# A change to a kernel

A Trainium2 kernel in raw Bass. Each change is traced through the code before it is run; then its result is given, and at the end why.

## The inputs

From the reference program:

~~~python
kernel_name = 'mk_macaron_d1_jaxref_r8_652b7c'
~~~

The reference program's inputs, by name, type and shape:

~~~text
L0_attn_x: float32 [2, 512, 512]
L0_attn_Wq: float32 [4096, 512]
L0_attn_Wk: float32 [1024, 512]
L0_attn_Wv: float32 [1024, 512]
L0_attn_Wo: float32 [512, 4096]
L0_attn_q_norm_w: float32 [128]
L0_attn_k_norm_w: float32 [128]
L0_ffn_gate_w: float32 [1792, 512]
L0_ffn_gate_su: float32 [1792, 4]
L0_ffn_gate_sv: float32 [4, 512]
L0_ffn_up_w: float32 [1792, 512]
L0_ffn_up_su: float32 [1792, 4]
L0_ffn_up_sv: float32 [4, 512]
L0_ffn_down_w: float32 [512, 1792]
L0_ffn_down_su: float32 [512, 4]
L0_ffn_down_sv: float32 [4, 1792]
~~~

## The kernel

This version passes the check below. Parts that the changes do not touch are left out, as marked.

~~~python
import itertools
from collections import namedtuple
from contextlib import ExitStack
import numpy as np
import concourse.bass as bass
from concourse import mybir
F32, F32R, I32 = mybir.dt.float32, mybir.dt.float32r, mybir.dt.int32
ALU = mybir.AluOpType
ACT = mybir.ActivationFunctionType
AX = mybir.AxisListType
P = 128
BANKS = 8
B, S, DM = 2, 512, 512
KC = DM // P
TB = S // P
H, HKV, HD = 32, 8, 128
G = H // HKV
# ... lines 18 to 27 left out
MASKED = -1e30
# ... lines 29 to 32 left out
COLS = dict(gu0=2 * DM, gu1=2 * DM, down=CH * DM)
START = dict(gu0=0, gu1=2 * DM, down=4 * DM)
# ... lines 35 to 56 left out
def build(nc, scaled, x_between, x, ffn_w, ffn_fac, ffn_fix, factor_lo, w_qkv, w_o, norm_w, out):
# ... lines 58 to 60 left out
    with ExitStack() as ctx:
        def sb(name, shape, dt=F32, stack=ctx):
            return stack.enter_context(nc.sbuf_tensor(name, [P, *shape], dt))
        def semaphore(name):
            return ctx.enter_context(nc.semaphore(name))
        full = [semaphore(f"full{i}") for i in range(BANKS)]
        evac = [semaphore(f"evac{i}") for i in range(BANKS)]
        banks = [ctx.enter_context(nc.psum_tensor(f"bank{i}", [P, 512], F32)) for i in range(BANKS)]
# ... lines 69 to 76 left out
        xn_hi, d_hi_done, kT_hi_done, qT_hi_done, probT_hi_done, oT_hi_done = (
            semaphore(f"{n}_hi_done") for n in ("xn", "d", "kT", "qT", "probT", "oT"))
# ... lines 79 to 91 left out
        xr, token_sums = [], []
        for u in range(PAIRS):
            with ExitStack() as before:
                xr += [sb(f"x_rows{2 * u + n}", [DM], F32, before) for n in range(2)]
                if u == 0:
                    fix_all = sb("fix", [2 * DM], F32R, before)
                elif u == 1:
                    fac_raw = {k: sb(f"fac_raw_{k}", [2 * P], F32, before)[0:STACK, :] for k in KINDS}
                elif u == 2:
                    fac_all = {k: sb(f"fac_{k}", [2 * P], F32R, before) for k in KINDS}
            sum_h = sb(f"sum_h{u}", [4, 2 * P], F32R)
            with ExitStack() as before:
                sum_f = sb(f"sum{u}", [4, 2 * P], F32, before)
            token_sums.append((sum_f, sum_h, sb(f"sum_l{u}", [4, 2 * P], F32R)))
        xnT_hi, xnT_lo = sb("xnT_hi", [KC, B * S], F32R), sb("xnT_lo", [KC, B * S], F32R)
        xn = sb("xn", [TB, DM])
        ident = sb("ident", [P])
        norm_ws, w_product, q_scale = sb("norm_ws", [2]), sb("w_product", [1]), sb("q_scale", [HKV])
        stats, mv = sb("stats", [B * TB, 6]), sb("mv", [B * TB, 2])
        ROOTS = 2 * (G + 1)
        row_roots = tuple(sb(f"row_root_{n}", [ROOTS]) for n in "myab")
        ln_roots = tuple(sb(f"ln_root_{n}", [TB]) for n in "myab")
        row_root, ln_root = row_roots[1][:, :].rearrange("p (u h) -> p u h", u=2), ln_roots[1]
        bias = sb("bias", [G, S])
        fac, fix = {k: t[0:STACK, :] for k, t in fac_all.items()}, fix_all[0:STACK, :]
        lo_rows = sb("lo_rows", [2])[0:STACK, :]
        LEFT, RIGHT = lo_rows[:, 0:1], lo_rows[:, 1:2]
        def weight_room(name, stack=ctx):
            return (sb(f"raw_{name}", [FFN_W], F32, stack), sb(f"w_h_{name}", [FFN_W], F32R, stack),
                    sb(f"w_l_{name}", [FFN_W], F32R, stack))
        def more_room(p, stack):
            return (sb(f"mixed{p}", [4, BLOCK], F32, stack), sb(f"mixed_h{p}", [3, BLOCK], F32R, stack),
                    sb(f"mixed_l{p}", [3, BLOCK], F32R, stack), sb(f"part{p}", [3, 2, S], F32, stack))
        def mix_room(p, stack):
            rounded = sb(f"mix_h{p}", [4, 2, S], F32R, stack)
            with ExitStack() as before:
                mix = sb(f"mix{p}", [4, 2, S], F32, before)
            return rounded, sb(f"mix_l{p}", [4, 2, S], F32R, stack), mix
        def gated_room(p, stack):
            return (sb(f"silu{p}", [CH, S], F32, stack), sb(f"d{p}", [CH, S], F32, stack),
                    sb(f"d_hi{p}", [CH, B, S], F32R, stack), sb(f"d_lo{p}", [CH, B, S], F32R, stack))
        with ExitStack() as first:
            mix_0 = mix_room(0, first)
        late_room = weight_room("late")
        with ExitStack() as first:
            early_room = weight_room("early", first)
            more_0 = more_room(0, first)
            distance = sb("distance", [S], I32, first)
            gated_0 = gated_room(0, first)
        fix_raw = more_0[3][:, 0, :, :].rearrange("p g c -> p (g c)")[0:STACK, :]
        with ExitStack() as last:
            d_hi_1, d_lo_1 = sb("d_hi1", [CH, B, S], F32R, last), sb("d_lo1", [CH, B, S], F32R, last)
            silu_1, d_1 = sb("silu1", [CH, S], F32, last), sb("d1", [CH, S], F32, last)
            sb("rows_end", [3 * 2 * 2 * HALF + 2 * (G + 1) * HD + LEAD * (G + 2) * HD - 2 * CH * B * S - 2 * CH * S], F32, last)
            mix_1, more_1 = mix_room(1, last), more_room(1, last)
        gated = [gated_0, (silu_1, d_1, d_hi_1, d_lo_1)]
        mixes, more = [mix_0, mix_1], [more_0, more_1]
        ahead_h, ahead_l = sb("ahead_h", [3, 2 * HALF], F32R), sb("ahead_l", [3, 2 * HALF], F32R)
        square = sb("square", [2, G + 1, HD])
# ... lines 151 to 157 stand in the diff
        oT_h, oT_l = sb("oT_h", [G, P], F32R), sb("oT_l", [G, P], F32R)
        x_ring = sb("x_ring", [2, DM])
        sums = sb("sums", [2, G + 1])
        neg_top, total, inverse = (sb(n, [G]) for n in ("neg_top", "total", "inverse"))
        whole = bias[:, :, :].rearrange("p g c -> p (g c)").rearrange("p (k c) -> p k c", k=KC)
        room = [early_room, late_room]
        qkv_raw = {name: late_room[0][:, n * 2 * HALF:(n + 1) * 2 * HALF] for n, name in enumerate(("b11", "b12", "b21", "b22"))}
        o_raw = late_room[0][:, 0:G * DM].rearrange("p (k c) -> p k c", k=G)
        qkv_h, qkv_l = ([part[:, k * 2 * HALF:(k + 1) * 2 * HALF] for k in range(4)] + [more[:, k, :] for k in range(3)]
                        for part, more in zip(late_room[1:], (ahead_h, ahead_l)))
        xn_flat = xn[:, :, :].rearrange("p t c -> p (t c)")
        qkv_raw.update(t1=xn_flat[:, 0:2 * HALF], t2=xn_flat[:, 2 * HALF:4 * HALF], t3=qkv_raw["b12"], t4=xn_flat[:, 2 * HALF:4 * HALF])
        pair_whole = [xn_flat[:, n * KC * 2 * P:(n + 1) * KC * 2 * P].rearrange("p (k c) -> p k c", k=KC) for n in range(2)]
        def unit(n):
            g, bi = divmod(n, B * TB)
            return g, *divmod(bi, TB)
        def seven(p, s):
            return s not in PLAIN[p]
        def gate_nth(p, s, c, b):
            return (p * STEPS + s) * CH * B + (GATED.index((c, b)) if seven(p, s) else b * CH + c)
        SCALES = [(0, kind) for kind in KINDS] + [(1, kind) for kind in KINDS] + [(2, "gu0"), (2, "gu1")]
        for s in range(2, STEPS - 1):
            SCALES += [(s + 1, "gu0"), (s + 1, "gu1"), (s, "down")]
        SCALES.append((STEPS - 1, "down"))
        SPLITS = []
        for p in range(2):
            SPLITS += [(p, 0, block) for block in (*A, "d0", "d1")] + [(p, 1, "a11"), (p, 1, "a12")]
            for s in range(1, STEPS):
                downs = [(p, s, "d0"), (p, s, "d1")]
                if not seven(p, s):
                    SPLITS += downs
                    continue
                SPLITS += [(p, s, block) for block in (("s1", "s2", "s3", "a22", "s4") if s == 1 else ("a22", "s2", "s1", "s3", "s4"))]
                after = [(p, s + 1, "a11"), (p, s + 1, "a12")] if s + 1 < STEPS else []
                SPLITS += downs + after if s == 1 else after + downs
                if after and not seven(p, s + 1):
                    SPLITS += [(p, s + 1, "a21"), (p, s + 1, "a22")]
        def split_nth(p, s, block):
            return SPLITS.index((p, s, block))
        def kind_of(block):
            return "down" if block[0] == "d" else "gu0" if block in ("a11", "a12") else "gu1"
        def place(p, block):
            raw, h, l = room[p]
            mixed, mixed_h, mixed_l, _ = more[p]
            if block[0] in "ad":
                at = ("a11", "a12", "a21", "a22", "d0", "d1").index(block)
                return tuple(t[:, at * BLOCK:(at + 1) * BLOCK] for t in (raw, h, l))
            m = int(block[1]) - 1
            if block == "s3":
                return mixed[:, m, :], *place(p, "a21")[1:]
            at = ("s1", "s2", "s4").index(block)
            return mixed[:, m, :], mixed_h[:, at, :], mixed_l[:, at, :]
        def sevens(p, s):
            return sum(seven(*at) for at in itertools.product(range(2), range(STEPS)) if at <= (p, s))
        def xn_nth(L, b, t):
            return (L * B + b) * TB + t
        XN_DVE = [(L, b, t) for L, b in ((0, 0), (0, 1), (1, 0), (1, 1), (2, 1)) for t in range(TB)]
        XN_POOL = [(2, 0, t) for t in range(TB)]
        LN_ORDER = [(0, 0, 0), (0, 1, 0), (1, 0, 0), (1, 1, 0), (2, 0, 0), (2, 1, 0)]
# ... lines 217 to 240 left out
        results = {}
        def tensor_program():
            made, taken, rotation = [0] * BANKS, [0] * BANKS, [range(BANKS)]
            def result(*key, bank=None):
                if bank is None:
                    bank = min(rotation[0], key=lambda i: taken[i])
                made[bank] += 1
                taken[bank] = len(results) + 1
                r = results[key] = Result(bank, made[bank])
                if r.nth > 1:
                    pe.wait_ge(evac[r.bank], r.nth - 1)
                return r, banks[r.bank]
            def matmul3(bank, left, right, first, last, more=False):
                (lh, ll), (rh, rl) = left, right
                pe.matmul(bank, lh, rh, start=first, stop=False, skip_group_check=more)
                pe.matmul(bank, lh, rl, start=False, stop=False, skip_group_check=more)
                return pe.matmul(bank, ll, rh, start=False, stop=last, skip_group_check=more)
            def scale_weights(s, kind):
# ... lines 259 to 261 left out
                for half in range(2):
                    r, bank = result("scale", s, kind, half)
# ... lines 264 to 266 left out
                    else:
                        for n in range(KC // 2):
                            k = half * (KC // 2) + n
                            last = pe.matmul(bank[:, n * 2 * P:(n + 1) * 2 * P], fix_all[:, k * P:(k + 1) * P], fac_all[kind][:, :],
                                             start=True, stop=True, skip_group_check=True)
                    last.then_inc(full[r.bank], 1)
            def turn_normed(L, b, blocks=range(TB)):
                for t in blocks:
# ... lines 275 to 278 left out
                    r, bank = result("xn", L, b, t)
# ... lines 280 to 282 left out
            def gate_up(p, s, c, b, halves=(0, 1)):
# ... lines 284 to 287 left out
                for half in halves:
                    r, bank = result("gate_up", p, s, c, b, half)
                    for k in range(KC):
                        w = START[KINDS[c]] + (2 * k + half) * P
                        w = slice(w, w + P)
                        tokens = slice(b * S, (b + 1) * S)
# ... lines 294 to 296 left out
            def first_gate_up(p):
                _, w_h, w_l = room[p]
                two = [result("gate_up", p, 0, 0, 0, half) for half in range(2)]
                pe.wait_ge(ffn_hi, split_nth(p, 0, "a12") + 1)
                pe.wait_ge(xn_hi, xn_nth(2 * p, 0, TB - 1) + 1)
                for part, (w_part, t_part) in enumerate(((w_h, xnT_hi), (w_h, xnT_lo), (w_l, xnT_hi))):
# ... lines 303 to 307 left out
                    for half, (r, bank) in enumerate(two):
                        for k in range(KC):
                            w = START["gu0"] + (2 * k + half) * P
                            last = pe.matmul(bank[:, :], w_part[:, w:w + P], t_part[:, k, 0:S],
# ... lines 312 to 314 left out
            def down(p, s, b, blocks=range(TB)):
# ... lines 316 to 318 left out
                for t in blocks:
                    r, bank = result("down", p, s, b, t)
# ... lines 321 to 334 left out
            def product(p, s, m):
# ... lines 336 to 342 left out
                else:
                    k, b = 2 * (int(tokens[1]) - 1), int(tokens[2]) - 1
                    t_h, t_l = (t[:, k:k + 2, b * S:(b + 1) * S] for t in (xnT_hi, xnT_lo))
                for half in range(2):
                    bank = {"x": None, "y": Y_BANKS[half], "z": Z_BANKS[half]}[sum_in]
                    r, bank = result("product", p, s, m, half, bank=bank)
# ... lines 349 to 406 left out
                    down(p, STEPS - 1, 0)
                else:
                    down(p, STEPS - 1, 0)
                    down(p, STEPS - 1, 1)
            def from_ffn_to_attention():
                gate_up(0, STEPS - 1, 0, 1, (1,))
                gate_up(0, STEPS - 1, 1, 1)
                turn_normed(1, 0)
                down(0, STEPS - 1, 1)
                for n in range(LEAD):
                    project(n, "left")
                    project(n, "right")
                    if n == 1:
                        turn_normed(1, 1, (0, 1))
                turn_rows(0)
                turn_normed(1, 1, (2, 3))
            def project(n, part):
                g, b, t = unit(n)
                if g == 0:
                    turned = results["xn", 1, b, t]
                    pe.wait_ge(evac[turned.bank], turned.nth)
                tokens = slice(b * S + t * P, b * S + (t + 1) * P)
                r, bank = result(part, n)
                for k in range(KC):
                    block = ("b1" if k < 2 else "b2") + ("1" if part == "left" else "2")
                    if n % (B * TB) == 0 and k % 2 == 0:
                        pe.wait_ge(qkv_lo, qkv_nth(g, block) + 1)
                    w_h, w_l = (w[:, k % 2 * HALF:(k % 2 + 1) * HALF] for w in qkv_place(g, block))
                    last = matmul3(bank[:, 0:HALF], (xnT_hi[:, k, tokens], xnT_lo[:, k, tokens]), (w_h, w_l), k == 0, k == KC - 1)
                last.then_inc(full[r.bank], 1)
            def product_qkv(n, m):
                g, b, t = unit(n)
                left, block = SEVEN_QKV[m]
                if n % (B * TB) == 0:
                    pe.wait_ge(qkv_lo, qkv_nth(g, block) + 1)
                if left[0] == "s":
                    u = n // 2 % PAIRS
                    if g == SEVEN_FROM:
                        pe.wait_ge(token_sums_lo, u + 1)
                    at = int(left[1]) - 1
                    tokens = [[part[:, at, k * P:(k + 1) * P] for part in token_sums[u][1:]] for k in range(2)]
                else:
                    start = b * S + (t + int(left[1]) - 1) * P
                    tokens = [[part[:, 2 * (int(left[2]) - 1) + k, start:start + P] for part in (xnT_hi, xnT_lo)] for k in range(2)]
                r, bank = result("seven", n, m, bank=None if m in (2, 5) else results["seven", n, 5].bank if m == 3 else 0)
                w_h, w_l = qkv_place(g, block)
                for k in range(2):
                    w = slice(k * HALF, (k + 1) * HALF)
                    last = matmul3(bank[:, 0:HALF], tokens[k], (w_h[:, w], w_l[:, w]), k == 0 and m in (1, 2, 5), k == 1, True)
                last.then_inc(full[r.bank], 1)
            def turn_rows(n):
                pe.wait_ge(rows_normed, n + 1)
                r, bank = result("turn_q", n)
                for h in range(G):
                    last = pe.transpose(bank[:, h * P:(h + 1) * P], rows[:, n % LEAD, h, :], ident[:, :])
                last.then_inc(full[r.bank], 1)
                r, bank = result("turn_k", n)
                pe.transpose(bank[:, 0:P], rows[:, n % LEAD, G, :], ident[:, :]).then_inc(full[r.bank], 1)
            def scores(n):
                keys = (unit(n)[2] + 1) * P
# ... lines 467 to 472 stand in the diff
                    last.then_inc(full[r.bank], 1)
            def turn_probabilities(n):
                for j in range(unit(n)[2] + 1):
                    r, bank = result("turn_prob", n, j)
                    for h in range(G):
                        if j == 0:
                            pe.wait_ge(prob_done, n * G + h + 1)
                        last = pe.transpose(bank[:, h * P:(h + 1) * P], prob[:, h, j * P:(j + 1) * P], ident[:, :])
                    last.then_inc(full[r.bank], 1)
            def weigh_values(n):
                _, b, i = unit(n)
                if paired(n):
                    pe.wait_ge(v_lo_done, n - FIRST_PAIRED + 1)
                else:
                    values = results["right", n]
                    pe.wait_ge(evac[values.bank], values.nth)
                r, bank = result("values", n)
                turned = [p_part[:, j, :, :].rearrange("p h q -> p (h q)") for j in range(i + 1) for p_part in (probT_h, probT_l)]
                for j in range(i + 1):
                    pe.wait_ge(probT_hi_done, probT_nth(n, j) + 1)
                    pe.matmul(bank[:, :], v_h[:, b, j, :], turned[2 * j], start=j == 0, stop=False)
                    pe.matmul(bank[:, :], v_l[:, b, j, :], turned[2 * j], start=False, stop=False)
                for j in range(i + 1):
                    r_turned = results["turn_prob", n, j]
                    pe.wait_ge(evac[r_turned.bank], r_turned.nth)
                    last = pe.matmul(bank[:, :], v_h[:, b, j, :], turned[2 * j + 1], start=False, stop=j == i)
                last.then_inc(full[r.bank], 1)
            def project_out(n):
                g = unit(n)[0]
                weighed = results["values", n]
                pe.wait_ge(evac[weighed.bank], weighed.nth)
                r, bank = result("out", n)
                for h in range(G):
                    if n % (B * TB) == 0:
                        pe.wait_ge(o_lo, g * G + h + 1)
                    last = matmul3(bank[:, :], (oT_h[:, h, :], oT_l[:, h, :]), (o_h[:, h, :], o_l[:, h, :]), h == 0, h == G - 1)
                last.then_inc(full[r.bank], 1)
            def slot(n):
                ahead = n + LEAD
                first, second = paired(ahead) and n % 2 == 0, paired(ahead) and n % 2 == 1
                if ahead == FIRST_PAIRED:
                    rotation[0] = range(1, BANKS)
                scores(n)
                if n:
                    weigh_values(n - 1)
                if first:
                    product_qkv(ahead, 1)
                    product_qkv(ahead, 2)
                elif second:
                    product_qkv(ahead - 1, 5)
                    product_qkv(ahead - 1, 7)
                elif ahead < UNITS:
                    project(ahead, "left")
                if n + 1 < UNITS:
                    turn_rows(n + 1)
                if ahead < FIRST_PAIRED:
                    project(ahead, "right")
                if n == UNITS - 1:
                    turn_normed(2, 0)
                if n:
                    project_out(n - 1)
                if first:
# ... lines 535 to 564 left out
        def scalar_program():
# ... lines 566 to 599 left out
            def turn_normed(L, b, blocks=range(TB)):
                for t in blocks:
                    r = results["xn", L, b, t]
                    cols = slice(b * S + t * P, b * S + (t + 1) * P)
                    act.wait_ge(full[r.bank], r.nth)
                    turned = banks[r.bank][:, :].rearrange("p (k c) -> p k c", k=KC)
                    if b and L != 1:
                        act.copy(whole[:, :, t * P:(t + 1) * P], turned)
                    act.copy(xnT_hi[:, :, cols], turned).then_inc(xn_hi, 1)
# ... lines 609 to 611 left out
            def gate(p, s, c, b):
# ... lines 613 to 615 left out
                act.activation(silu[:, c, :], banks[r.bank][:, :], ACT.Silu).then_inc(evac[r.bank], 1)
# ... lines 617 to 621 left out
            def partial_sum(p, s, m, half):
                r = results["product", p, s, m, half]
                act.wait_ge(full[r.bank], r.nth)
                act.copy(more[p][3][:, (1, 6, 7).index(m), half, :], banks[r.bank][:, :]).then_inc(evac[r.bank], 1)
            def silu_of(p, s, c, b):
                silu, _, _, _ = gated[p]
                at = GATED.index((c, b))
                if (c, b) == (1, 0):
                    r = results["product", p, s, 4, 0]
                    act.wait_ge(full[r.bank], r.nth)
                    act.activation(silu[:, at % 2, :], banks[r.bank][:, :], ACT.Silu).then_inc(evac[r.bank], 1)
# ... lines 633 to 746 left out
                    else:
                        act.wait_ge(w_in["qkv"], 16 * (g + 1))
                    before = [(g0, b0) for g0 in range(g) for b0, at in QKV_BLOCKS[g0].items() if at == QKV_BLOCKS[g][block]]
                    if before:
                        r = last_with(*before[-1])
                        act.wait_ge(full[r.bank], r.nth)
                    act.copy(qkv_place(g, block)[0], qkv_raw[block]).then_inc(qkv_hi, 1)
            def token_sums_round(u):
                act.wait_ge(x_kept, 16 * B * TB)
                act.wait_ge(token_sums_done, 4 * (u + 1))
                act.copy(token_sums[u][1][:, :, :], token_sums[u][0][:, :, :]).then_inc(token_sums_hi, 1)
            def split_o(g, chunks):
                act.wait_ge(w_in["o"], 16 * (g + 1))
                if g:
                    r = results["out", g * B * TB - 1]
                    act.wait_ge(full[r.bank], r.nth)
                for k in chunks:
                    act.copy(o_h[:, k, :], o_raw[:, k, :]).then_inc(o_hi, 1)
            def project_left(n):
                r = results["left", n]
                act.wait_ge(full[r.bank], r.nth)
                act.copy(rows[:, n % LEAD, 0:LEFT_HEADS, :],
                         banks[r.bank][:, 0:HALF].rearrange("p (h d) -> p h d", h=LEFT_HEADS)).then_inc(evac[r.bank], 1)
            def project_right(n):
                _, b, t = unit(n)
                r = results["right", n]
                act.wait_ge(full[r.bank], r.nth)
                keys_end = HALF - HD
                act.copy(rows[:, n % LEAD, LEFT_HEADS:G + 1, :],
                         banks[r.bank][:, 0:keys_end].rearrange("p (h d) -> p h d", h=G + 1 - LEFT_HEADS)).then_inc(rows_copied, 1)
                act.copy(v_h[:, b, t, :], banks[r.bank][:, keys_end:HALF]).then_inc(v_hi_done, 1)
            def take_sum(n, m):
                r = results["seven", n, m]
                act.wait_ge(full[r.bank], r.nth)
                heads = slice(0, LEFT_HEADS) if m == 1 else slice(LEFT_HEADS, G + 2)
                act.copy(rows[:, (n + (m == 7)) % LEAD, heads, :],
                         banks[r.bank][:, 0:HALF].rearrange("p (h d) -> p h d", h=LEFT_HEADS)).then_inc(evac[r.bank], 1)
            def take_left(n):
                r = results["seven", n, 4]
                act.wait_ge(full[r.bank], r.nth)
                act.copy(rows[:, (n + 1) % LEAD, 0:LEFT_HEADS, :],
                         banks[r.bank][:, 0:HALF].rearrange("p (h d) -> p h d", h=LEFT_HEADS)).then_inc(evac[r.bank], 1)
            def values_hi(n):
                for u, m in ((n, 3), (n + 1, 5)):
                    _, b, t = unit(u)
                    r = results["seven", n, m]
                    act.wait_ge(evac[r.bank], r.nth)
                    act.copy(v_h[:, b, t, :], rows[:, u % LEAD, G + 1, :]).then_inc(v_hi_done, 1)
            def turn_rows(n):
                g, _, t = unit(n)
                if n % (B * TB) == 0:
                    act.wait_ge(q_scale_done, 1 + g + 1)
                r = results["turn_q", n]
                act.wait_ge(full[r.bank], r.nth)
                act.activation(qT_h[:, :, :], banks[r.bank][:, :].rearrange("p (h q) -> p h q", h=G), ACT.Copy,
                               scale=q_scale[:, g:g + 1]).then_inc(qT_hi_done, 1)
                r = results["turn_k", n]
                act.wait_ge(full[r.bank], r.nth)
                act.copy(kT_h[:, t * P:(t + 1) * P], banks[r.bank][:, 0:P]).then_inc(kT_hi_done, 1)
# ... lines 806 to 812 stand in the diff
                    if h == G - 1:
                        last.then_inc(exp_done, 1)
            def probabilities(n):
                keys = (unit(n)[2] + 1) * P
                act.wait_ge(inverse_done, n + 1)
                for h in range(G):
                    p = prob[:, h, 0:keys]
                    act.activation(p, p, ACT.Copy, scale=inverse[:, h:h + 1]).then_inc(prob_done, 1)
            def turn_probabilities(n, blocks=None):
                for j in blocks or range(unit(n)[2] + 1):
                    r = results["turn_prob", n, j]
                    act.wait_ge(full[r.bank], r.nth)
                    act.copy(probT_h[:, j, :, :], banks[r.bank][:, :].rearrange("p (h q) -> p h q", h=G)).then_inc(probT_hi_done, 1)
            def weigh_values(n):
                r = results["values", n]
                act.wait_ge(full[r.bank], r.nth)
                act.copy(oT_h[:, :, :], banks[r.bank][:, :].rearrange("p (h q) -> p h q", h=G)).then_inc(oT_hi_done, 1)
            def slot(n):
                g, at = divmod(n, B * TB)
                soon = G // 2 if unit(n)[2] == 1 else G if unit(n)[2] == 0 or n + LEAD < UNITS else G - 1
                exponentials(n, range(soon))
                if n:
                    weigh_values(n - 1)
                exponentials(n, range(soon, G))
                probabilities(n)
                ahead = n + LEAD
                if ahead < FIRST_PAIRED:
                    project_left(ahead)
                elif ahead < UNITS:
                    take_sum(ahead, 1) if n % 2 == 0 else take_sum(ahead - 1, 7)
                if n + 1 < UNITS:
                    turn_rows(n + 1)
                if n % 2 == 0 and paired(n + 2):
                    values_hi(n + 2)
                if ahead < FIRST_PAIRED:
                    project_right(ahead)
                elif ahead >= UNITS and n < UNITS - 1:
                    split(1, 0, *(("a11", "a12"), ("a21", "a22"), ("d0", "d1"))[ahead - UNITS])
                splits = QKV_WHEN[g + 1 >= SEVEN_FROM].get(at, ()) if g < HKV - 1 else ()
                behind = g + 1 == SEVEN_FROM and at == 3
                if not behind:
                    split_qkv(g + 1, *splits)
                if 0 <= n - LEAD - 1 < PAIRS:
                    token_sums_round(n - LEAD - 1)
                if at == 0:
                    split_o(g, (0, 1))
                if paired(ahead):
                    take_sum(ahead, 6) if n % 2 == 0 else take_left(ahead - 1)
                if n == UNITS - 1:
                    turn_normed(2, 0, (0, 1))
                turn_probabilities(n)
                if n == UNITS - 1:
                    turn_normed(2, 0, (2, 3))
                if at == 0:
                    split_o(g, (2, 3))
                if behind:
                    split_qkv(g + 1, *splits)
            load_first()
            act.wait_ge(fix_in, 32)
# ... lines 872 to 895 left out
        def vector_program():
            done = [0]
            def own_step(instruction):
                instruction.then_inc(own, 1)
                done[0] += 1
            def own_wait():
                if done[0]:
                    dve.wait_ge(own, done[0])
            def inverse_root(tiles, mean_square, eps, cols, scale=1.0):
                m, y, a, b = (t[:, cols] for t in tiles)
                own_wait()
                yield own_step(dve.tensor_scalar(m, mean_square, scale, eps, ALU.mult, ALU.add))
                own_wait()
                yield own_step(dve.tensor_scalar(y.bitcast(I32), m.bitcast(I32), -0.5, ROOT_MAGIC, ALU.mult, ALU.add))
                for newton in range(NEWTONS):
                    own_wait()
                    yield own_step(dve.scalar_tensor_tensor(a, y, -0.5, y, ALU.mult, ALU.mult))
                    own_wait()
                    yield own_step(dve.tensor_tensor(b, a, m, ALU.mult))
                    own_wait()
                    last = dve.scalar_tensor_tensor(y, b, 1.5, y, ALU.add, ALU.mult)
                    yield own_step(last) if newton < NEWTONS - 1 else last
            def statistics(t):
                own_step(dve.bn_stats(stats[:, t, :], xr[t][:, :]))
            def normal_roots(L, b, blocks=range(TB)):
                own_wait()
                for t in blocks:
                    last = dve.bn_aggr(mv[:, b * TB + t, :], stats[:, b * TB + t, :])
                own_step(last)
# ... lines 925 to 938 left out
            def scale_weights(s, kind):
                raw = early_room[0]
                dve.wait_ge(w_in[kind], 16 * (s + 1))
                for half in range(2):
                    r = results["scale", s, kind, half]
                    cols = slice(START[kind] + half * DM, START[kind] + (half + 1) * DM)
                    dve.wait_ge(full[r.bank], r.nth)
                    dve.tensor_tensor(raw[:, cols], banks[r.bank][:, :], raw[:, cols], ALU.mult).then_inc(evac[r.bank], 1)
            def turn_normed(L, b, blocks=range(TB)):
                for t in blocks:
                    r = results["xn", L, b, t]
                    cols = slice(b * S + t * P, b * S + (t + 1) * P)
                    dve.wait_ge(xn_hi, xn_nth(L, b, t) + 1)
                    dve.tensor_tensor(xnT_lo[:, :, cols], banks[r.bank][:, :].rearrange("p (k c) -> p k c", k=KC),
                                      xnT_hi[:, :, cols].bitcast(F32), ALU.subtract).then_inc(evac[r.bank], 1)
# ... lines 954 to 956 left out
            def gated_up(p, s, c, b):
# ... lines 958 to 961 left out
                dve.tensor_tensor(d[:, c, :], banks[up.bank][:, :], silu[:, c, :], ALU.mult).then_inc(evac[up.bank], 1)
# ... lines 963 to 966 left out
            def down(p, s, b, blocks=range(TB)):
                for t in blocks:
# ... lines 969 to 971 left out
                    dve.scalar_tensor_tensor(row, banks[r.bank][:, :], 0.5, row, ALU.mult, ALU.add).then_inc(evac[r.bank], 1)
# ... lines 973 to 975 left out
            def add_up(p, s, c, b, half):
# ... lines 977 to 985 left out
                dve.tensor_tensor((d if half else silu)[:, at % 2, :], banks[r.bank][:, :],
                                  more[p][3][:, (1, 6, 7).index(before), half, :], ALU.add).then_inc(evac[r.bank], 1)
            def gated_product(p, s, c, b):
                silu, d, _, _ = gated[p]
                at = GATED.index((c, b))
                if (c, b) == (1, 0):
# ... lines 992 to 995 left out
                    dve.tensor_tensor(d[:, at % 2, :], banks[up.bank][:, :], silu[:, at % 2, :], ALU.mult).then_inc(evac[up.bank], 1)
# ... lines 997 to 1091 left out
                    product_lo(p, STEPS - 2, 0, 1)
                    down(p, STEPS - 2, 0)
                    gate_up(p, STEPS - 1, 0, 0)
                    down(p, STEPS - 2, 1)
                    scale_weights(STEPS - 1, "down")
                    gate_up(p, STEPS - 1, 1, 0)
                    down(p, STEPS - 1, 0)
                else:
                    added_product(p, STEPS - 1, 0, 1)
                    product_lo(p, STEPS - 1, 0, 1)
                    down(p, STEPS - 1, 0)
                    down(p, STEPS - 1, 1)
            def from_ffn_to_attention():
                normal_roots(1, 0)
                gate_up(0, STEPS - 1, 0, 1)
                normalize(1, 0)
                gate_up(0, STEPS - 1, 1, 1)
                turn_normed(1, 0)
                down(0, STEPS - 1, 1)
                normal_roots(1, 1)
                values_lo(0)
                normalize(1, 1)
                values_lo(1)
                turn_normed(1, 1, (0, 1))
                sum_squares(0)
                sum_squares(1)
                pair_roots(0)
                values_lo(2)
                sum_squares(2)
                values_lo(3)
                dve.wait_ge(q_scale_done, 1 + HKV)
                dve.wait_ge(bias_done, 1 + 2 * G)
                turn_rows(0)
                turn_normed(1, 1, (2, 3))
            def values_lo(n):
                _, b, t = unit(n)
                r = results["right", n]
                dve.wait_ge(v_hi_done, n + 1)
                dve.tensor_tensor(v_l[:, b, t, :], banks[r.bank][:, HALF - HD:HALF], v_h[:, b, t, :].bitcast(F32),
                                  ALU.subtract).then_inc(evac[r.bank], 1)
            def sum_squares(n):
                dve.wait_ge(squares_done, n + 1)
                dve.tensor_reduce(sums[:, n % 2, :], square[:, n % 2, :, :], AX.X, ALU.add).then_inc(sums_done, 1)
            def pair_roots(n):
                dve.wait_ge(sums_done, n + 2)
                dve.wait_ge(rows_normed, n)
                for last in inverse_root(row_roots, sums[:, :, :].rearrange("p u h -> p (u h)"), RMS_EPS, slice(0, ROOTS), 1.0 / HD):
                    pass
                last.then_inc(root_done, 1)
            def turn_rows(n):
                g, _, t = unit(n)
                r = results["turn_q", n]
                dve.wait_ge(qT_hi_done, n + 1)
                dve.scalar_tensor_tensor(qT_l[:, :, :], banks[r.bank][:, :].rearrange("p (h q) -> p h q", h=G), q_scale[:, g:g + 1],
                                         qT_h[:, :, :].bitcast(F32), ALU.mult, ALU.subtract).then_inc(evac[r.bank], 1)
                r = results["turn_k", n]
                cols = slice(t * P, (t + 1) * P)
                dve.wait_ge(kT_hi_done, n + 1)
                dve.tensor_tensor(kT_l[:, cols], banks[r.bank][:, 0:P], kT_h[:, cols].bitcast(F32), ALU.subtract).then_inc(evac[r.bank], 1)
# ... lines 1151 to 1156 stand in the diff
                    dve.tensor_tensor_reduce(prob[:, h, 0:keys], banks[r.bank][:, 0:keys], bias[:, h, S - keys:S],
                                             -(2.0 ** -g), -MASKED, ALU.add, ALU.min, neg_top[:, h:h + 1]).then_inc(evac[r.bank], 1)
            def invert_sums(n):
                dve.wait_ge(exp_done, n + 1)
                dve.reciprocal(inverse[:, :], total[:, :]).then_inc(inverse_done, 1)
            def turn_probabilities(n):
                for j in range(unit(n)[2] + 1):
                    r = results["turn_prob", n, j]
                    dve.wait_ge(probT_hi_done, probT_nth(n, j) + 1)
                    dve.tensor_tensor(probT_l[:, j, :, :], banks[r.bank][:, :].rearrange("p (h q) -> p h q", h=G),
                                      probT_h[:, j, :, :].bitcast(F32), ALU.subtract).then_inc(evac[r.bank], 1)
            def weigh_values(n):
                r = results["values", n]
                dve.wait_ge(oT_hi_done, n + 1)
                dve.tensor_tensor(oT_l[:, :, :], banks[r.bank][:, :].rearrange("p (h q) -> p h q", h=G), oT_h[:, :, :].bitcast(F32),
                                  ALU.subtract).then_inc(evac[r.bank], 1)
            def project_out(n):
                g, b, t = unit(n)
                r = results["out", n]
                row = x_ring[:, n % 2, :]
                dve.wait_ge(ring_in[n % 2], 16 * (n // 2 + 1))
                dve.wait_ge(full[r.bank], r.nth)
                dve.tensor_tensor(row if g < HKV - 1 else xr[b * TB + t][:, :], banks[r.bank][:, :], row, ALU.add).then_inc(evac[r.bank], 1)
            def add_products(n, m):
                r, taken = results["seven", n, m], results["seven", n, {2: 1, 5: 7, 3: 6}[m]]
                heads = slice(0, LEFT_HEADS) if m == 2 else slice(LEFT_HEADS, G + 2)
                row = rows[:, (n + (m == 5)) % LEAD, heads, :]
                dve.wait_ge(evac[taken.bank], taken.nth)
                dve.wait_ge(full[r.bank], r.nth)
                dve.tensor_tensor(row, banks[r.bank][:, 0:HALF].rearrange("p (h d) -> p h d", h=LEFT_HEADS), row,
                                  ALU.add).then_inc(evac[r.bank], 1)
            def output_statistics(n):
                _, b, t = unit(n)
                r = results["out", n]
                dve.wait_ge(evac[r.bank], r.nth)
                statistics(b * TB + t)
            def slot(n):
                late = n + LEAD >= UNITS
                scores(n)
                ahead = n + LEAD
                if ahead - 1 < FIRST_PAIRED:
                    sum_squares(ahead - 1)
                if ahead == UNITS:
                    sum_squares(n + 2)
                    sum_squares(n + 3)
                if n == UNITS - 3:
                    output_statistics(n - 2)
                first = late or unit(n)[2] == 1
                if n and first:
                    weigh_values(n - 1)
                invert_sums(n)
                if n and not first:
                    weigh_values(n - 1)
                if n % 2 == 0 and paired(n + 2) and ahead < UNITS:
                    sum_squares(n + 2)
                    sum_squares(n + 3)
                if n % 2 == 0 and n + LEAD - 2 < UNITS:
                    pair_roots(n + LEAD - 2)
                if n == UNITS - 3:
                    normal_roots(2, 0)
# ... lines 1217 to 1267 left out
        def pool_program():
# ... lines 1269 to 1278 left out
            def mix_weights(p, s, first=True, second=True):
# ... lines 1280 to 1292 left out
                if first:
                    pool.tensor_tensor(s1, a21, a22, ALU.add).then_inc(weights_mixed, 1)
# ... lines 1295 to 1300 left out
            def whole_tokens(p):
# ... lines 1302 to 1304 left out
                for k, at in ((0, 0), (2, 3)):
                    pool.tensor_tensor(mixed_tokens(p, at), xnT_hi[:, k:k + 2, 0:S].bitcast(F32), xnT_lo[:, k:k + 2, 0:S].bitcast(F32),
                                       ALU.add).then_inc(whole_done, 1)
# ... lines 1308 to 1334 left out
            def sum_tokens(u):
# ... lines 1336 to 1342 left out
                cols = slice(b * S + t * P, b * S + (t + 2) * P)
                pool.tensor_tensor(whole_pair, xnT_hi[:, :, cols].bitcast(F32), xnT_lo[:, :, cols].bitcast(F32),
                                   ALU.add).then_inc(whole_pair_done, 1)
# ... lines 1346 to 1348 left out
                pool.tensor_tensor(s1, a21, a22, ALU.add).then_inc(token_sums_done, 1)
# ... lines 1350 to 1376 left out
            def norm_rows(n):
                pool.wait_ge(root_done, n // 2 + 1)
                row = rows[:, n % LEAD, 0:G + 1, :]
                by = row_root[:, n % 2, :].unsqueeze(2).to_broadcast([P, G + 1, HD])
# ... lines 1381 to 1466 left out
            pool.iota(distance[:, :], pattern=[[1, S]], base=-(S - P), channel_multiplier=-1).then_inc(bias_done, 1)
            pool.wait_ge(bias_done, 1)
            for h in range(G):
                pool.tensor_scalar(bias[:, h, :], distance[:, :], float(np.float32(SLOPE0 ** (h + 1))), None,
                                   ALU.mult).then_inc(bias_done, 1)
            pool.wait_ge(bias_done, 1 + G)
            for h in range(G):
                pool.affine_select(out=bias[:, h, :], in_=bias[:, h, :], compare_op=ALU.is_ge, fill=MASKED, base=S - P,
                                   pattern=[[-1, S]], channel_multiplier=1).then_inc(bias_done, 1)
# ... lines 1476 to 1490 left out
        def sync_program():
# ... lines 1492 to 1500 left out
            def load_ffn(s, kind):
# ... lines 1502 to 1504 left out
                cols = slice(START[kind], START[kind] + COLS[kind])
                sp.dma_start(early_room[0][:, cols], ffn_w[s, :, cols]).then_inc(w_in[kind], 16)
            def keep_scaled(s, kind):
                r = results["scale", s, kind, 1]
                sp.wait_ge(evac[r.bank], r.nth)
                cols = slice(START[kind], START[kind] + COLS[kind])
                sp.dma_start(scaled[s, :, cols], early_room[0][:, cols]).then_inc(w_out[kind], 16)
            def load_scaled(s, kind):
# ... lines 1513 to 1515 left out
                cols = slice(START[kind], START[kind] + COLS[kind])
                sp.dma_start(late_room[0][:, cols], scaled[s, :, cols]).then_inc(w_in[kind], 16)
# ... lines 1518 to 1625 left out
def kernel(**inputs):
# ... lines 1627 to 1660 left out
    args.append(nc.dram_tensor("y", (B, S, DM), F32, kind="ExternalOutput").ap())
# ... lines 1662 to 1665 left out
~~~

## The check

Each version is built for the chip and then run in the instruction-level simulator with its race detector on. The run must end, and the outputs must be finite and agree with the reference within bounds. A version can fail by a data race, a semaphore race, a deadlock, NaN or inf, wrong values, a read of memory that it has not written, or a refusal by the build. The simulator fills memory that was never written with NaN and refuses most reads of bytes that still belong to an earlier tile.

## Change 1, to the kernel above

~~~diff
--- before.py
+++ after.py
@@ -151,7 +151,8 @@
         rows = sb("rows", [LEAD, G + 2, HD])
         o_h, o_l = sb("o_h", [G, DM], F32R), sb("o_l", [G, DM], F32R)
         v_h, v_l = sb("v_h", [B, TB, HD], F32R), sb("v_l", [B, TB, HD], F32R)
-        kT_h, kT_l = sb("kT_h", [S], F32R), sb("kT_l", [S], F32R)
+        kT = sb("kT", [2, S], F32R)
+        kT_h, kT_l = kT[:, 0, :], kT[:, 1, :]
         qT_h, qT_l = sb("qT_h", [G, P], F32R), sb("qT_l", [G, P], F32R)
         prob = sb("prob", [G, S])
         probT_h, probT_l = sb("probT_h", [TB, G, P], F32R), sb("probT_l", [TB, G, P], F32R)
@@ -467,6 +468,17 @@
                 turned_q, turned_k = results["turn_q", n], results["turn_k", n]
                 pe.wait_ge(evac[turned_q.bank], turned_q.nth)
                 pe.wait_ge(evac[turned_k.bank], turned_k.nth)
+                if keys == P:
+                    for h in range(0, G, 2):
+                        r, bank = result("scores", n, h)
+                        for head in (h, h + 1):
+                            cols = (head - h) * 2 * P
+                            pe.matmul(bank[:, cols:cols + 2 * P], qT_h[:, head, :], kT[:, :, 0:P], start=True, stop=False,
+                                      skip_group_check=True)
+                            last = pe.matmul(bank[:, cols:cols + P], qT_l[:, head, :], kT_h[:, 0:P], start=False, stop=True,
+                                             skip_group_check=True)
+                        last.then_inc(full[r.bank], 1)
+                    return
                 for h in range(G):
                     r, bank = result("scores", n, h)
                     last = matmul3(bank[:, 0:keys], (qT_h[:, h, :], qT_l[:, h, :]), (kT_h[:, 0:keys], kT_l[:, 0:keys]), True, True)
@@ -806,7 +818,7 @@
             def exponentials(n, heads):
                 keys = (unit(n)[2] + 1) * P
                 for h in heads:
-                    r = results["scores", n, h]
+                    r = results["scores", n, h - h % 2 if keys == P else h]
                     act.wait_ge(evac[r.bank], r.nth)
                     p = prob[:, h, 0:keys]
                     last = act.activation(p, p, ACT.Exp, bias=neg_top[:, h:h + 1], scale=-1.0, accum_out=total[:, h:h + 1])
@@ -1151,6 +1163,21 @@
             def scores(n):
                 g, _, i = unit(n)
                 keys = (i + 1) * P
+                if keys == P:
+                    two = [results["scores", n, h] for h in range(0, G, 2)]
+                    for h, r in zip(range(0, G, 2), two):
+                        dve.wait_ge(full[r.bank], r.nth)
+                        rests = banks[r.bank][:, :].rearrange("p (h m c) -> p h m c", h=2, m=2)[:, :, 1, :]
+                        own_step(dve.tensor_tensor(prob[:, h:h + 2, 0:P], rests, bias[:, h:h + 2, S - P:S], ALU.add))
+                    for h in range(G):
+                        r = two[h // 2]
+                        if h == 0:
+                            own_wait()
+                        last = dve.tensor_tensor_reduce(prob[:, h, 0:P], banks[r.bank][:, h % 2 * 2 * P:h % 2 * 2 * P + P],
+                                                        prob[:, h, 0:P], -(2.0 ** -g), -MASKED, ALU.add, ALU.min, neg_top[:, h:h + 1])
+                        if h % 2:
+                            last.then_inc(evac[r.bank], 1)
+                    return
                 for h in range(G):
                     r = results["scores", n, h]
                     dve.wait_ge(full[r.bank], r.nth)
~~~

### Trace

1. Hunks in diff order.
- Allocation: `kT = sb("kT", [2, S], F32R)` replaces two `[S]` tensors. `kT_h` and `kT_l` become views of it.
- PE `scores`: when `keys == P`, two results (keys h = 0 and 2) replace four. Each bank holds two heads of 256 columns, with two matmuls per head.
- ACT `exponentials`: the result key becomes `h - h % 2` when `keys == P`.
- DVE `scores`: when `keys == P`, two `tensor_tensor` ops write `prob`, then four `tensor_tensor_reduce` ops. It uses `own`, and `evac` on odd heads.

2. Allocation. Two tensors of 512·4 bytes were 4096 bytes per partition, and one of 2·512·4 is also 4096, so the total does not grow. The writers `act.copy(kT_h[:, t * P:(t + 1) * P], ...)` and `dve.tensor_tensor(kT_l[:, cols], ..., kT_h[:, cols].bitcast(F32), ...)` slice 2-D views. They hit rows 0 and 1 of `kT` in the same columns as before.

3. Does PE read `kT` only after it is written? For a unit with t = 0, `turn_rows` writes columns 0:128 of both halves. The read `kT[:, :, 0:P]` takes columns 0:128 of half 0 and of half 1. PE waits on `evac[turned_k.bank]`, which DVE increments with the `kT_l` write after `dve.wait_ge(kT_hi_done, n + 1)`. Both halves are covered. The retained wait on `turned_q` covers `qT_h` and `qT_l` in the same way.

4. Can the next write to `kT` meet this read? ACT writes `kT_h` for n+1 only after `full` of `turn_k` n+1. PE issues that transpose after `scores(n)`, and the Trainium skill states that matmuls start and complete in program order. Even if the detector took the whole span from column 0 of half 0 to column 127 of half 1, the order holds.

5. PSUM contents by hand for h = 0. Head 0, first matmul: start=True, columns 0:256, moving operand 2×128 = 256 elements. Columns 0:128 hold qh·kh and 128:256 hold qh·kl. Second matmul: start=False on 0:128, bits set, so ql·kh is added. Head 1, first matmul: start=True on 256:512 clears the bits of the whole bank. Does that damage head 0? The Trainium skill on PSUM says only bits are cleared, not data, and head 0 gets no further matmul. Head 1's second matmul adds on 256:384, whose bits its own first matmul has just set. All three products survive for both heads; M = 128 covers all four quadrants.

6. Stop flags. Columns 128:256 and 384:512 never receive stop=True. On the chip `last_mm` has no observable effect by the same skill, and all these calls carry `skip_group_check=True`. Whether the simulator keeps a pending mark over such columns for the next user of the bank is not shown. The Trainium skill does not say.

7. Operand form. The output is `[P, 256]` and the moving operand `[P, 2, 128]`; counts agree, 256 ≤ 512, and both free steps stay within a partition. Output 1024 bytes at byte 0 or 1024 lies in one 2 KiB bank. The hardware pattern is legal; no printed line shows a builder check of equal rank.

8. DVE operand shapes. `rests` splits 512 columns as h=2, m=2, c=128 and takes m=1, giving columns 128:256 and 384:512, shape [P, 2, 128]. `bias[:, h:h+2, S-P:S]` and `prob[:, h:h+2, 0:P]` match it. The second pass reads `h % 2 * 2 * P`, that is 0, 256, 0, 256 with width 128. Each instruction has one PSUM and one SBUF input, and writes SBUF. In the reduce, output and second input name the same bytes elementwise.

9. Is the same-engine read of `prob` after its write closed? The skill warns that DVE's drain is no fence. Both first-pass ops go through `own_step`, so `done[0]` rises by two before `own_wait()` at h == 0, which waits for exactly that total. The later heads are queued behind that wait. Only DVE steps raise `own` in the printed lines, so no other increment can meet the wait.

10. Earlier readers of `prob`. PE transposes of unit n-1 read it. PE issues the scores of n later, so `full` of the first scores result implies they are complete; ACT finished with unit n-1 before `prob_done`, which those transposes waited for. The new early write to heads 0 and 1 therefore has its order. `neg_top` follows the same chain, since ACT's Exp of n-1 precedes `prob_done`.

11. ACT side. For t = 0, h = 0, 1, 2, 3 look up keys 0, 0, 2, 2; both exist. `evac` rises at h = 1 and h = 3, once per result, so counts match `made`. Head 0's reduce precedes head 1's in DVE's strict FIFO, and the increment hangs on head 1. The passing code relies on similar coverage through `exp_done`, attached only to head G-1. The bank is released after its last read, the second reduce, with the `rests` read finished through `own`.

12. Could the changed bank rotation deadlock or break a held bank? Each t = 0 unit makes 2 results instead of 4. Choice is least recently used, so a new result meets an equally old or older one in program order. Products 3 and 5 share a bank without restart; fewer results between them cannot make that bank be taken sooner. Bank 0 is outside the rotation for the paired units.

13. Labels do shift, which matters where bank numbers are fixed: bank 0 at `FIRST_PAIRED`, and `Y_BANKS`/`Z_BANKS` in the later FFN. Those transitions partly lie in omitted lines and no circular wait appears in the printed ones. DVE now waits for both results before releasing either, but it drained scores in order before too: PE's second scores result never needs the first one's release, because the rotation has at least seven banks.

14. Arithmetic. Before: (qh·kh + qh·kl + ql·kh) + bias. Now: (qh·kl + bias) + (qh·kh + ql·kh). Masked entries stay near -1e30, and bias over 128 keys is modest, so the difference is fp32 rounding. Scale and minimum arguments are unchanged.

15. Weighing. The riskiest access is the second pass reading `prob` just written by the same engine, closed by `own_wait()`. Next is the double start in one bank, closed by the finished state of head 0. What remains open is the unstopped columns, the operand rank and the shifted bank labels, none with a shown failure. The forecast is a pass.

Verdict before the run: it passes the check (chance of passing: 77 in 100).

### Result

The version passed the check. It also gave the right result on a Trainium2 chip.

## Why change 1 passed

A near version was refused by the build:

~~~text
AssertionError: Matmult output 0 (bank0): the access pattern [[512, 128], [0, 2], [1, 128]] ([step, count] pairs, steps in elements) names some elements more than once. No semaphore wait can go between two writes of one instruction, and bass does not define which of them stays (an accumulating DMA loses additions). Name each element once, or split the instruction into several, each waiting for the one before to complete.
  line 1627, in build: tensor_program()
  line 561, in tensor_program: slot(n)
  line 521, in slot: scores(n)
  line 475, in scores: last = pe.matmul(bank[:, 0:keys].unsqueeze(1).to_broadcast([P, 2, keys]), qT_h[:, h, :], kT[:, :, 0:keys],
~~~

From that version to this one (the hunks that bear on the fault; one other is left out):

~~~diff
--- before.py
+++ after.py
@@ -469,12 +469,18 @@
                 pe.wait_ge(evac[turned_q.bank], turned_q.nth)
                 pe.wait_ge(evac[turned_k.bank], turned_k.nth)
+                if keys == P:
+                    for h in range(0, G, 2):
+                        r, bank = result("scores", n, h)
+                        for head in (h, h + 1):
+                            cols = (head - h) * 2 * P
+                            pe.matmul(bank[:, cols:cols + 2 * P], qT_h[:, head, :], kT[:, :, 0:P], start=True, stop=False,
+                                      skip_group_check=True)
+                            last = pe.matmul(bank[:, cols:cols + P], qT_l[:, head, :], kT_h[:, 0:P], start=False, stop=True,
+                                             skip_group_check=True)
+                        last.then_inc(full[r.bank], 1)
+                    return
                 for h in range(G):
                     r, bank = result("scores", n, h)
-                    if 2 * keys <= S:
-                        pe.matmul(bank[:, 0:keys], qT_l[:, h, :], kT_h[:, 0:keys], start=True, stop=False)
-                        last = pe.matmul(bank[:, 0:keys].unsqueeze(1).to_broadcast([P, 2, keys]), qT_h[:, h, :], kT[:, :, 0:keys],
-                                         start=False, stop=True)
-                    else:
-                        last = matmul3(bank[:, 0:keys], (qT_h[:, h, :], qT_l[:, h, :]), (kT_h[:, 0:keys], kT_l[:, 0:keys]), True, True)
+                    last = matmul3(bank[:, 0:keys], (qT_h[:, h, :], qT_l[:, h, :]), (kT_h[:, 0:keys], kT_l[:, 0:keys]), True, True)
                     last.then_inc(full[r.bank], 1)
             def turn_probabilities(n):
@@ -1158,4 +1164,19 @@
                 g, _, i = unit(n)
                 keys = (i + 1) * P
+                if keys == P:
+                    two = [results["scores", n, h] for h in range(0, G, 2)]
+                    for h, r in zip(range(0, G, 2), two):
+                        dve.wait_ge(full[r.bank], r.nth)
+                        rests = banks[r.bank][:, :].rearrange("p (h m c) -> p h m c", h=2, m=2)[:, :, 1, :]
+                        own_step(dve.tensor_tensor(prob[:, h:h + 2, 0:P], rests, bias[:, h:h + 2, S - P:S], ALU.add))
+                    for h in range(G):
+                        r = two[h // 2]
+                        if h == 0:
+                            own_wait()
+                        last = dve.tensor_tensor_reduce(prob[:, h, 0:P], banks[r.bank][:, h % 2 * 2 * P:h % 2 * 2 * P + P],
+                                                        prob[:, h, 0:P], -(2.0 ** -g), -MASKED, ALU.add, ALU.min, neg_top[:, h:h + 1])
+                        if h % 2:
+                            last.then_inc(evac[r.bank], 1)
+                    return
                 for h in range(G):
                     r = results["scores", n, h]
~~~

The easiest place to break is how the product `qh·kl` joins the sum. The near version let one matmul write its output twice, through `bank[:, 0:keys].unsqueeze(1).to_broadcast([P, 2, keys])`. The build refused it: the message prints the pattern `[[512, 128], [0, 2], [1, 128]]` and says that it "names some elements more than once". The rule comes from that message.

This version writes `bank[:, cols:cols + 2 * P]`, 256 distinct columns per head, so `qh·kh` and `qh·kl` land side by side. DVE adds the second part through `rests`.

Two risks follow. The second head's `start=True` clears the bits of the whole bank, but by the PSUM page not the data. Head 0 is safe because its accumulating `qT_l` matmul is issued before head 1's start. The reduces then read `prob` that DVE has just written, and a DVE read after write needs a wait or an explicit drain. `own_step` on both adds and `own_wait()` at `h == 0` supply it, before all four reduces.

`evac` rises after the odd head's reduce, the last read of that bank.

The trace in hindsight. The forecast was right. Steps 5 and 9 decided it: the data survive the second start, and `own_wait()` covers both adds. Step 7 checked the output's columns without naming the once-only rule on which the near version fell. Step 13 is right that "DVE now waits for both results before releasing either": the release at h = 1 follows both adds. Its remark "it drained scores in order before too" would not rule out a circular wait by itself; the reason that does is the one it gives next, that PE's second result goes to another bank and needs no release of the first. Step 12's claim "cannot make that bank be taken sooner" was argued from the rotation rule without counting banks, and step 13 left the relabelled banks to omitted lines. The pass settles for the checker the unstopped columns, the operand rank and the bank labels; the chip run gave the right result too.

To carry over. When several matmuls are folded into one with a wider moving operand, check that its output pattern names each PSUM element once, that every head's accumulation is finished before the next `start=True` in that bank, and that the added DVE pass is separated from its DVE reader by a wait or an explicit drain.
